# A change to a kernel

A Trainium2 kernel in Tile. Each change is traced through the code before it is run; then its result is given, and at the end why.

## The inputs

From the reference program:

~~~python
kernel_name = 'mk_gnn_preln_d1_gnn_r8_ca77dd'
_drawn_inputs = setup_inputs
def setup_inputs(seed: int=0):
    np.random.seed(seed)
    _w = jnp.asarray
    def _rec_inputs():
        import jax
        import jax.numpy as jnp
        _gk = jax.random.key(seed)
        x = -0.000202 + 1 * jax.random.normal(jax.random.fold_in(_gk, 1), (6250, 128), jnp.float32)
        src = jax.random.randint(jax.random.fold_in(_gk, 2), (200000,), 0, 6250, jnp.int32)
        dst = jnp.minimum((6250 * jax.random.uniform(jax.random.fold_in(_gk, 3), (200000,)) ** 2.0).astype(jnp.int32), 49999)
        _o = jnp.argsort(dst, stable=True)
        src = src[_o]
        dst = dst[_o]
        edge_attr_20 = jax.random.uniform(jax.random.fold_in(_gk, 11), (200000, 20), jnp.float32, 0.0, 1)
        edge_weight1 = jax.random.uniform(jax.random.fold_in(_gk, 13), (200000, 1), jnp.float32, 0.0, 1)
        return (x, src, dst, edge_attr_20, edge_weight1)
    x, src, dst, edge_attr_20, edge_weight1 = _rec_inputs()
    def _L0_gnn_setup():
        import jax, jax.numpy as jnp
        import numpy as np
        N_ATOMS = 6250
        N_PAIRS = 200000
        F = 128
        NF = 128
        RBF = 20
        LOG2 = float(np.log(2.0))
        def shifted_softplus(x):
            return jax.nn.softplus(x) - LOG2
        key = jax.random.key(seed)
        ks = jax.random.split(key, 12)
        inv = lambda n: 1.0 / np.sqrt(n)
        return {'atomic_embedding': jax.random.normal(ks[0], (N_ATOMS, F), jnp.float32), 'pair_indices': jax.random.randint(ks[1], (2, N_PAIRS), 0, N_ATOMS, jnp.int32), 'f_ij': jax.random.uniform(ks[2], (N_PAIRS, RBF), jnp.float32), 'f_ij_cutoff': jax.random.uniform(ks[3], (N_PAIRS, 1), jnp.float32), 'W_in': jax.random.normal(ks[4], (F, NF), jnp.float32) * inv(F), 'W_f1': jax.random.normal(ks[5], (RBF, NF), jnp.float32) * inv(RBF), 'b_f1': jnp.zeros((NF,), jnp.float32), 'W_f2': jax.random.normal(ks[6], (NF, NF), jnp.float32) * inv(NF), 'b_f2': jnp.zeros((NF,), jnp.float32), 'W_o1': jax.random.normal(ks[7], (NF, F), jnp.float32) * inv(NF), 'b_o1': jnp.zeros((F,), jnp.float32), 'W_o2': jax.random.normal(ks[8], (F, F), jnp.float32) * inv(F), 'b_o2': jnp.zeros((F,), jnp.float32)}
    _L0_gnn_all = _L0_gnn_setup()
    _L0_gnn_in = {k: v for k, v in _L0_gnn_all.items() if k in ('W_in', 'W_f1', 'b_f1', 'W_f2', 'b_f2', 'W_o1', 'b_o1', 'W_o2', 'b_o2')}
    del _L0_gnn_all
    return {'x': x, 'src': src, 'dst': dst, 'edge_attr_20': edge_attr_20, 'edge_weight1': edge_weight1, 'L0_gnn_W_in': _L0_gnn_in['W_in'], 'L0_gnn_W_f1': _L0_gnn_in['W_f1'], 'L0_gnn_b_f1': _L0_gnn_in['b_f1'], 'L0_gnn_W_f2': _L0_gnn_in['W_f2'], 'L0_gnn_b_f2': _L0_gnn_in['b_f2'], 'L0_gnn_W_o1': _L0_gnn_in['W_o1'], 'L0_gnn_b_o1': _L0_gnn_in['b_o1'], 'L0_gnn_W_o2': _L0_gnn_in['W_o2'], 'L0_gnn_b_o2': _L0_gnn_in['b_o2']}
def setup_inputs(seed=0):
    import zlib
    import numpy as np
    out = dict(_drawn_inputs(seed))
    spreads = {'L0_gnn_b_f1': (0.0, 0.1),
     'L0_gnn_b_f2': (0.0, 0.1),
     'L0_gnn_b_o1': (0.0, 0.1),
     'L0_gnn_b_o2': (0.0, 0.1)}
    factors = {}
    for name, (base, spread) in spreads.items():
        noise = np.random.default_rng([zlib.crc32(name.encode()), seed]).standard_normal(out[name].shape)
        drawn = base * np.exp(spread * noise) if base else spread * noise
        out[name] = jnp.asarray(drawn.astype(out[name].dtype))
    for name, factor in factors.items():
        out[name] = (out[name] * factor).astype(out[name].dtype)
    return out
~~~

## The kernel

This version passes the check below. Parts that the changes do not touch are left out, as marked.

~~~python
from contextlib import ExitStack
import concourse.bass as bass
import concourse.tile as tile
from concourse import mybir
from concourse._compat import with_exitstack
F32 = mybir.dt.float32
BF16 = mybir.dt.bfloat16
I32 = mybir.dt.int32
I16 = mybir.dt.int16
F16 = mybir.dt.float16
AF = mybir.ActivationFunctionType
ALU = mybir.AluOpType
AX = mybir.AxisListType
PSUM = bass.MemoryType.PSUM
DRAM = bass.MemoryType.DRAM
SP = mybir.EngineType.SP
EPS = 1e-5
P = 128
SC = 1024
SEG = 512
GRP = 16
CAP = 32
OVC = 64
SLOTS = GRP * CAP + OVC
MP0 = 16
MPGAPS = (2,)
MPEND = 1
RND = 8
RKQ = 8
ULAG = 5
AT = {
    "pm": (-4, "D2"), "perm": (-3, "PE2"), "gft": (-2, "A0"), "ci": (-1, "PE2"), "ci_out": (0, "AE"), "fg_1": (-12, "A2"),
    "fg_2": (-11, "D2"), "fg_3": (-10, "A2"), "fg_4": (-9, "D2"), "fg_max": (-8, "D2"), "fg_rel": (-9, "DR"),
    "fg_oh": (-7, "D2"), "rk_group": (-11, "DR"), "rk_local": (-7, "D2"), "rk_count": (-10, "PE2"),
    "rk_own": (-9, "D0"), "rk_over": (-7, "PE2"), "rk_slot": (-6, "D1"), "v_row": (0, "PE2"),
    "hi": (-3, "A2"), "lo": (-2, "DR"), "mid": (-1, "A0"), "rem": (-1, "D2"),
    "so0": (-4, "D2"), "so1": (-2, "D2"), "so2": (-1, "DR"), "evac": (1, "DM"), "unit": (0, "PE2"),
    "stat": (-1, "DR"), "rs0": (0, "AX"), "norm": (0, "D2"), "tp": (1, "PE2"), "relu": (2, "AE"), "mm": (2, "PE1"),
    "x1": (3, "L"), "rm": (3, "D0"), "x2": (3, "A2"), "x3": (4, "DR"), "fmax": (-4, "D2"), "f1": (0, "A1"),
    "f2": (0, "D2"), "f3": (1, "A2"), "f4": (1, "D2"), "l_eq": (1, "DM"), "l_count": (2, "PE2"), "l_dup": (1, "D0"),
    "l_scan": (1, "D1"), "l_before": (1, "PE2"), "l_index": (1, "D0"), "l_id": (2, "DR"), "l_place": (4, "PE2"),
    "l_take": (1, "D0"), "l_dg": (0, "AE"), "l_same": (1, "D0"), "l_sum": (1, "PE2"), "l_copy": (1, "L"),
    "l_ji": (1, "DM"), "l_int": (4, "L"),
}
MAGIC = 12582912.0
BIG = 1024
SW = 16
LEARLY = 8
LLATE = 12
LCAP = 7
LFIRST = 3
LREST = 36
PREP_GAP = 9
TAIL_AHEAD = 5
WIN = 21
WSEG = 256
HB = 64
NR = 3 * WIN
GW = 2 * WIN
FC = 21
NF = 3 * FC
KZ = NF + 1
OHR = 64
GRPR = OHR + GW
LOCR = GRPR + 1
KN = LOCR + 1
RW = KN
WNG = 11
PTB = 1
NACC = 4
FPARTS = ((0, 3), (3, 2), (5, 1))
CQ = 16
EARLY_N = 256
ZMAX = 60.0
@with_exitstack
def tile_gnn(ctx: ExitStack, tc: tile.TileContext, x, fB, fG, dstT, cT, srcT, srcr, srci, dstr, win_, wf1, wfg, wf2, b1c,
             bias, bo1c, wo1, wo2, consts, ident, out, n_edges):
    nc = tc.nc
    N = out.shape[0]
    NP = x.shape[0]
    NB, RB, BE = fB.shape
    EP = NB * BE
    KF = 6 * RB
    K1 = KF + 3
    FE = RB * BE // P
    NSC = EP // SC
    HALF = NSC // 2
    NCH = -(-n_edges // P)
    NQ = -(-NCH // 4)
    NPT = NP // P
    S = plan(NQ, NP)
    items, itL, itG, itV = S["items"], S["L"], S["G"], S["V"]
    NT = len(items)
    groups = node_groups(NP)
    tgroups = [(g * 512, min(4, (NP - g * 512) // P)) for g in range(-(-NP // 512))]
    NG = len(groups)
    caps = S["caps"]
    ACC_R = NP + P
    GN = NP // GRP
    ZR = 10 if ACC_R % 10 == 0 else 1
    K1_END, K2_END, K3_END = 2, 24, 170
    Z2, Z3 = [0, 1, 1, 2, 2, 3, 3, 4, 4, 5], range(18, 58, 4)
    NGQ, NS = len(itG), len(itL)
    NBL = -(-NS * SEG // BE)
    rounds, uslots, units = S["rounds"], S["uslots"], S["units"]
    LB, LE = listed(NS)
    CE = min(128, EP // P)
    CB = min(4 * NS + 64, EP // P)
    lend = itL[LE - 1]
    plain_n = {}
    for t, (kind, n) in enumerate(items):
        if kind == "V" or kind == "L" and not LB <= n < LE:
            plain_n[t] = len(plain_n)
    scat = [0] * (NT + 60)
    for t, (kind, n) in enumerate(items):
        if kind != "G":
# ... lines 117 to 127 left out
    pg = ctx.enter_context(tc.tile_pool(name="pg", bufs=2))
# ... lines 129 to 132 left out
    ps = edge.enter_context(tc.tile_pool(name="ps", bufs=2, space=PSUM))
    accs = []
    for k in range(NACC):
        a_ = dp.tile([ACC_R + LR, P], F32, name=f"acc{k}")
        accs.append(a_)
# ... lines 138 to 172 left out
    for i in range(2):
        rec_ = cp.tile([P, 4 * RKQ * RW + P - RW], BF16, name=f"rec{i}")
        recs.append(rec_)
# ... lines 176 to 339 left out
    def load_g(m):
# ... lines 341 to 343 left out
        _, (reg,) = nc.values_load_multi_w_load_instructions(
            base_i[pp:pp + 1, hh, 2 * j:2 * j + 1], engines=[SP], min_val=0, max_val=caps[s],
            skip_runtime_bounds_check_because="clamped on the chip to [0, top]")
        nc.sync.dma_start(t_[OHR:OHR + GW], tab[bass.ds(reg * 3, 3 * GW), :].rearrange("(n k) f -> n k f", k=3))
        wng[m] = t_
    def load_pair(s):
        pp, hh = s % HALF, s // HALF
        top = caps[s]
# ... lines 352 to 360 left out
        _, regs = nc.values_load_multi_w_load_instructions(
            base_i[pp:pp + 1, hh, 0:4], engines=[SP], min_val=0, max_val=top,
            skip_runtime_bounds_check_because="clamped on the chip to [0, top]")
# ... lines 364 to 367 left out
    def z_ops(t):
        kind, n = items[t]
        z = ps.tile([P, 512], F32, tag="A", name="z", bufs=2)
# ... lines 371 to 377 left out
    def ci_pe(t):
# ... lines 379 to 383 left out
        if items[t][0] == "G":
            del gft[t]
    def ci_out(t):
        kind, n = items[t]
        ct = st[t].pop("ct")
        if kind == "G":
# ... lines 390 to 405 left out
    def s1_oh(t):
        kind, n = items[t]
# ... lines 408 to 420 left out
    def s1_eq(t):
        if t not in plain_n:
            return
        kind, n = items[t]
        eq = wk.tile([P, 4, P], F32, tag="eq", name="eq", bufs=2)
        st[t]["eq"] = eq
        if kind == "V":
# ... lines 428 to 560 left out
    def xg_ops(t):
        kind, n = items[t]
# ... lines 563 to 571 left out
        if kind == "G":
# ... lines 573 to 584 left out
        W = ps.tile([P, 4, P], F32, tag="A", name="W", bufs=2)
# ... lines 586 to 589 left out
    def front(t):
        a, b = t - 1, t + 1
        fast = xg_ops(b) if b < NT else []
        low = b >= NT or items[b][0] != "L" or items[b][1] % 2
        zs = z_ops(b) if b < NT else []
        bias = bias_ops(a, low) if 0 <= a < NT else []
        if b < NT and items[b][0] != "L":
# ... lines 597 to 612 left out
    def s2_copy(t):
        kind, n = items[t]
        xc = wk.tile([P, 4, P], F32, tag="xc", name="xc")
        for c in range(4):
# ... lines 617 to 620 left out
            if kind == "V" and (2 * c + 2) * OVC > OVC * min(RKQ, NGQ - RKQ * n):
# ... lines 622 to 629 left out
    def s2_m(t):
        kind, n = items[t]
        if kind == "G":
            r, j = divmod(n, RND)
            if j == 0:
                mrs[r] = pg.tile([P, 4, RND, P], F32, tag="mr", name="mr")
# ... lines 636 to 644 left out
    def s3_pe(t):
# ... lines 646 to 649 left out
        for h in range(2):
# ... lines 651 to 654 left out
            st[t]["p"].append(pp)
# ... lines 656 to 661 left out
    def s3_idx(t):
        if t not in plain_n:
            return
        kind, n = items[t]
        s = st[t]["s"]
        jf = sp_.tile([P, 4], F32, tag="jf", name="jf")
        if kind == "V":
# ... lines 669 to 711 left out
    def rank_group(r):
# ... lines 713 to 721 left out
        G = wk.tile([P, 4 * RKQ, GRP], BF16, tag="G", name="G", bufs=1)
        nc.vector.tensor_tensor(G[:, :nc4], iot[:, :GRP].unsqueeze(1).to_broadcast(n),
                                cnt.unsqueeze(2).to_broadcast(n), op=ALU.is_equal)
        rk[r] = {"G": G[:, :nc4], "n": nc4, "srcf": srcf, "cnt": cnt}
# ... lines 726 to 738 left out
    def rank_count(r):
        n = rk[r]["n"]
        t = ps.tile([P, 512], F32, tag="B", name="rkp", bufs=4)
        before_me(t[:, :n * GRP], rk[r]["G"].rearrange("p x g -> p (x g)"), GRP, own=True)
# ... lines 743 to 746 left out
        nc.vector.tensor_reduce(rank, rk[r]["ps"][:, :n * GRP].rearrange("p (x g) -> p x g", g=GRP), axis=AX.X,
                                op=ALU.max)
# ... lines 749 to 801 left out
    def part_hi(r, s):
        n = len(rounds[r])
        pts[r, s] = wk.tile([P, 3, RND, P], BF16, tag="pt", name="ptm", bufs=PTB)
        nc.scalar.copy(pts[r, s][:, 0, :n], mrs[r][:, s, :n])
    def part_lo(r, s):
        n = len(rounds[r])
        v = mrs[r][:, s, :n]
        nc.vector.tensor_tensor(v, v, pts[r, s][:, 0, :n], op=ALU.subtract)
    def part_mid(r, s):
        n = len(rounds[r])
        nc.scalar.copy(pts[r, s][:, 1, :n], mrs[r][:, s, :n])
    def part_rem(r, s):
        n = len(rounds[r])
        nc.vector.tensor_tensor(pts[r, s][:, 2, :n], mrs[r][:, s, :n], pts[r, s][:, 1, :n], op=ALU.subtract)
    sos = {}
    def unit_oh(r, s, h):
        n = len(rounds[r])
# ... lines 819 to 823 left out
    def unit_pe(r, s):
        ts = []
        for g in range(4):
            t = ps.tile([P, 512], F32, tag="B", name="un", bufs=4)
            ts.append(t)
        n = len(rounds[r])
        for j in range(n):
            for k in range(3):
                for g in range(4):
                    v = slice(g * CAP, (g + 1) * CAP)
                    nc.tensor.matmul(ts[g][:, :GN], pts[r, s][v, k, j], sos[r, s, j][v],
                                     start=(j == 0 and k == 0), stop=(j == n - 1 and k == 2))
        un[r, s] = ts
# ... lines 837 to 844 left out
    def s3_scatter(t):
        kind, n = items[t]
        if kind == "G":
# ... lines 848 to 880 left out
    with tc.manual_schedule():
# ... lines 882 to 885 left out
        for i in range(3):
            ft_ = cp.tile([P, SC], BF16, name=f"ft{i}")
            fts.append(ft_)
# ... lines 889 to 995 left out
        for i in range(2):
            m_ = cp.tile([P, 4, 132], F32, name=f"m{i}")
            nc.vector.tensor_copy(m_[:, :, 128:129], wgt.unsqueeze(1).to_broadcast([P, 4, 1]))
            ms.append(m_)
# ... lines 1000 to 1006 left out
        def at(i, point, fn, *a):
            hooks.setdefault((i, point), []).append((fn, a))
# ... lines 1009 to 1034 left out
            t_ = pg.tile([HALF, 2, SEG], I32, tag="mr", name="half")
# ... lines 1036 to 1175 left out
        for r in range(NV):
# ... lines 1177 to 1193 left out
            assert k <= i + AT["pm"][0]
# ... lines 1195 to 1212 left out
        for w in range((LE - LB) // SW):
            for g in range(4):
                n = LB + SW * (w - 1) + 4 * g
                i = itL[n] + 2 if w else 6 + 2 * g
                while w and (i not in isg or i in units):
# ... lines 1218 to 1227 left out
            assert i + 1 <= itL[LB + SW * w] + 1, (w, i)
# ... lines 1229 to 1247 left out
        for r, us in enumerate(uslots):
            for s, k in enumerate(us):
                for h in range(3):
                    d, point = AT[f"so{h}"]
                    at(max(k + d, us[s - 1]) if s else k + d, point, unit_oh, r, s, h)
# ... lines 1253 to 1265 left out
        for i in range(max(NT + 7, uslots[-1][-1] + 2, r0_at + 2, lend + 30)):
# ... lines 1267 to 1310 left out
            if 0 <= i - 2 < NT and items[i - 2][0] == "L" and i - 2 not in plain_n:
                s3_scatter(i - 2)
            run(i, "S")
        assert not hooks, hooks.keys()
# ... lines 1315 to 1320 left out
    fps = ps.tile([1, 8], F32, tag="A", name="fps", bufs=2)
# ... lines 1322 to 1371 left out
            z = ps.tile([P, P], F32, tag="A", name="fz", bufs=2)
# ... lines 1373 to 1380 left out
            W = ps.tile([P, P], F32, tag="A", name="fW", bufs=2)
# ... lines 1382 to 1434 left out
            tl[g]["z"] = z
        def t_ln(g):
            w = tgroups[g][1] * P
            z = tl[g]["z"]
            e = tk.tile([P, 512], F32, tag="e", name="te")
            nc.scalar.activation(e[:, :w], z[:, :w], AF.Abs, bias=bo1_sb)
            nc.scalar.activation(e[:, :w], e[:, :w], AF.Exp, scale=-1.0)
            l = tk.tile([P, 512], F32, tag="l", name="tl")
            nc.scalar.activation(l[:, :w], e[:, :w], AF.Ln, bias=half, scale=0.5)
            tl[g]["l"] = l
        def t_act(g):
            w = tgroups[g][1] * P
            a = tk.tile([P, 512], F32, tag="a", name="ta")
            nc.vector.scalar_tensor_tensor(a[:, :w], tl[g]["z"][:, :w], nbo1, tl[g]["l"][:, :w], op0=ALU.max,
                                           op1=ALU.add)
            tl[g]["act"] = a
        def t_y(g):
            y = pt.tile([P, 4, P], F32, tag="y", name="ty")
            for t in range(tgroups[g][1]):
                nc.tensor.matmul(y[:, t, :], tl[g]["act"][:, t * P:(t + 1) * P], wo2_sb, start=True, stop=True)
            tl[g]["y"] = y
        def t_out(g):
            o, T = tgroups[g]
            w = T * P
            y = tk.tile([P, 4, P], F32, tag="yo", name="yo")
            nc.vector.tensor_tensor(y[:, :T], tl[g]["y"][:, :T], xl[g][:, :T], op=ALU.add)
            if N - o >= w:
                nc.sync.dma_start(rows(out, o, T), wide(y[:, :T], T))
            else:
                n = min(T, 2)
                for h in range(T // n):
                    b = o + h * n * P
                    full, rest = divmod(min(max(N - b, 0), n * P), n)
                    if full:
                        nc.sync.dma_start(out[b:b + full * n, :].rearrange("(p t) f -> p t f", t=n),
                                          y[:full, h * n:(h + 1) * n])
                    if rest:
                        nc.sync.dma_start(out[b + full * n:b + full * n + rest, :].rearrange("(p t) f -> p t f", p=1),
                                          y[full:full + 1, h * n:h * n + rest])
            del tl[g]
        for g in range(min(TAIL_AHEAD, TG)):
            for k in (1, 2, 3):
                t_load(g, k)
        for j in range(-1, TG + 4):
            if TAIL_AHEAD <= j + TAIL_AHEAD < TG:
                for k in (1, 2, 3):
                    t_load(j + TAIL_AHEAD, k)
            if j + 1 < TG:
                t_sum1(j + 1)
                t_sum2(j + 1)
            if 0 <= j < TG:
                t_tp(j)
            if 0 <= j - 1 < TG:
                t_cp(j - 1)
                t_z(j - 1)
            if 0 <= j - 3 < TG:
                t_act(j - 3)
                t_y(j - 3)
            if 0 <= j - 1 < TG:
                t_ln(j - 1)
            if 0 <= j - 4 < TG:
                t_out(j - 4)
def sorted_quads(nq):
    qs, q = [], MP0
    while q < nq - MPEND:
        qs.append(q)
        q += MPGAPS[(len(qs) - 1) % len(MPGAPS)]
    return qs[:len(qs) - (nq - len(qs)) % 2]
def listed(ns):
    k = (ns - LEARLY - LLATE) // SW
    b = (ns - LLATE - SW * k) // 4 * 4
    return b, b + SW * k
def clear(i, busy, n=1):
    while any(i + k in busy for k in range(n)):
        i += 1
    return i
def node_groups(n):
    first = min(EARLY_N, n)
    return [(0, first // P)] + [(o, min(2, (n - o) // P)) for o in range(first, n, 256)]
def plan(nq, np_):
    qs = sorted_quads(nq)
    kind = {q: m for m, q in enumerate(qs)}
    items, L, G, V = [], [], [], []
    due = None
    for q in range(nq):
        if q in kind:
            G.append(len(items))
            items.append(("G", kind[q]))
            if len(G) % RKQ == 0 or len(G) == len(qs):
                due = len(G)
        else:
            L.append(len(items))
            items.append(("L", len(L) - 1))
            if due:
                V.append(len(items))
                items.append(("V", len(V) - 1))
                due = None
    assert len(L) % 2 == 0 and len(V) == -(-len(G) // RKQ)
    rounds = [G[r:r + RND] for r in range(0, len(G), RND)]
    grouped, used, uslots, end = set(G), set(), [], 0
    for r, ts in enumerate(rounds):
        a = ts[-1] + ULAG
        last = r == len(rounds) - 1
        step = 3 if last else (rounds[r + 1][-1] - ts[-1]) / 4
        us = []
        for s in range(4):
            i = max(a + int(s * step), end + (3 if last else 4))
            while i in V or not last and i < len(items) - 3 and i + 3 in grouped:
                i += 1
            end = i
            used.add(i)
            us.append(i)
        uslots.append(us)
    groups = node_groups(np_)
    prep = {g: clear(7 + PREP_GAP * (g - 1), used, 2) - 1 for g in range(1, len(groups))}
    def ready(i):
        return min([groups[g][0] for g in prep if prep[g] + AT["x3"][0] >= i], default=np_)
    ns2 = len(L) // 2
    caps = [ready(L[2 * p] - 5 if p > 1 else 0) - WIN for p in range(ns2)]
    caps += [ready(G[m] - 3) - GW for m in range(0, len(G), 2)]
    return {"items": items, "L": L, "G": G, "V": V, "rounds": rounds, "uslots": uslots, "units": used, "prep": prep,
            "caps": caps}
def _layout(inputs):
    import numpy as np
    p = "L0_gnn_"
    x = np.asarray(inputs["x"])
    src, dst = np.asarray(inputs["src"]), np.asarray(inputs["dst"])
    f, c = np.asarray(inputs["edge_attr_20"]), np.asarray(inputs["edge_weight1"])
    n, e = x.shape[0], src.shape[0]
    rb = f.shape[1]
    be = 4 * SC
    np_ = -(-n // P) * P
    ep = -(-e // be) * be
    pad = ep - e
    xp = np.pad(x, ((0, np_ - n), (0, 0)))
    fp = np.pad(f, ((0, pad), (0, 0)))
    srcp = np.concatenate([src, (np.arange(pad) * (n // P) % n).astype(src.dtype)])
    dstp = np.pad(dst, (0, pad), mode="edge")
    n_sc = ep // SC
    nch = -(-e // P)
    nq = -(-nch // 4)
    pl = plan(nq, np_)
    mq = sorted_quads(nq)
    order = [q for q in range(nq) if q not in mq] + mq + list(range(nq, ep // SEG))
    ns, ng = nq - len(mq), len(mq)
    edges = (np.array(order)[:, None] * SEG + np.arange(SEG)).reshape(-1)
    fp, srcp, dstp = fp[edges], srcp[edges], dstp[edges]
    cp = np.pad(c[:, 0], (0, pad))[edges]
    g0, g1 = ns * SEG, (ns + ng) * SEG
    caps = np.array(pl["caps"] + [np_ - 2 * WIN] * (n_sc - len(pl["caps"])), np.float32)
    lane = np.arange(P)
    con = np.zeros((P, 28), np.float32)
    con[:, 0] = lane % HB // 3
    con[:, 1] = np.power(3.0, 63.0 - lane)
    con[:, 2] = 2.0 * con[:, 1]
    con[:, 3] = np_ + lane
    con[:, 4] = 0.5
    con[:, 13] = lane
    con[:, 14] = np_ // GRP // 2 - con[:, 3]
    con[:6 * rb, 15] = 1.0 / 6
    con[6 * rb:6 * rb + 3, 15] = 1.0 / 3
    for h in range(2):
        rows = np.arange(h * (n_sc // 2), (h + 1) * (n_sc // 2))
        con[:n_sc // 2, 5 + h] = caps[rows]
        con[:n_sc // 2, 16 + h] = rows >= ns // 2
        con[:n_sc // 2, 18 + h] = WIN * (rows >= ns // 2)
    con[:2 * FC, 21] = 1.0
    con[:FC, 22] = 1.0
    con[NF, 21:23] = 1.0
    con[[FC - 1, 2 * FC - 1, NF - 1], 23] = 1.0
    con[LOCR, 24] = con[LOCR, 25] = 1.0
    con[GRPR, 25] = np_ // GRP
    part = np.array([0, 0, 0, 1, 1, 2])
    for r in range(6 * rb + 3):
        con[r, 7 + (part[r // rb] if r < 6 * rb else r - 6 * rb)] = 1.0
    for r in range(3):
        con[r, 10 + r] = con[HB + r, 10 + r] = 1.0
    idt = np.eye(P).astype(np.float32)
    wf1, bf1 = np.asarray(inputs[p + "W_f1"]), np.asarray(inputs[p + "b_f1"])
    return {
        "x": xp,
        "fB": fp.reshape(-1, be, rb).transpose(0, 2, 1),
        "fG": np.concatenate([fp, cp[:, None]], 1)[g0:g1].reshape(-1, P, rb + 1).transpose(1, 0, 2).reshape(P, -1),
        "dstT": dstp[g0:g1].reshape(-1, P).T,
        "cT": cp.reshape(-1, P).T,
        "srcT": srcp.reshape(-1, P).T,
        "srcr": srcp.reshape(-1, SC),
        "srci": srcp.reshape(-1, 2, P).transpose(0, 2, 1).reshape(-1, SC),
        "dstr": dstp.reshape(-1, SC),
        "win": np.asarray(inputs[p + "W_in"]),
        "wf1": np.concatenate([wf1] * 6 + [bf1[None]] * 3, 0),
        "wfg": np.concatenate([wf1, np.zeros((1, P), np.float32)] * 3 + [bf1[None]], 0),
        "wf2": np.asarray(inputs[p + "W_f2"]),
        "b1c": bf1.reshape(-1, 1),
        "bias": np.stack([np.asarray(inputs[p + "b_f2"]), np.asarray(inputs[p + "b_o2"])]),
# ... lines 1630 to 1635 left out
def kernel(**inputs):
# ... lines 1637 to 1642 left out
    for name, a in _layout(inputs).items():
        a = np.ascontiguousarray(a)
        arrays[f"in_{name}_dram"] = a
        args.append(nc.dram_tensor(f"in_{name}_dram", a.shape, mybir.dt.from_np(a.dtype), kind="ExternalInput").ap())
    args.append(nc.dram_tensor("out_0_dram", (n_nodes, P), F32, kind="ExternalOutput").ap())
# ... lines 1648 to 1651 left out
~~~

## The check

Each version is built for the chip and then run in the instruction-level simulator with its race detector on. The run must end, and the outputs must be finite and agree with the reference within bounds. A version can fail by a data race, a semaphore race, a deadlock, NaN or inf, wrong values, a read of memory that it has not written, or a refusal by the build. The simulator fills memory that was never written with NaN and refuses most reads of bytes that still belong to an earlier tile. Tile gives a tile its slot at its first write; tiles of one tag take their slots in the order in which the code first writes them, while other ready work may be reordered; a deadlock over slots is found when the kernel is built.

## Change 1, to the kernel above

~~~diff
--- before.py
+++ after.py
@@ -28,6 +28,9 @@
 RND = 8
 RKQ = 8
 ULAG = 5
+UGAP = 4
+USTEP = 4
+ULAST = 3
 AT = {
     "pm": (-4, "D2"), "perm": (-3, "PE2"), "gft": (-2, "A0"), "ci": (-1, "PE2"), "ci_out": (0, "AE"), "fg_1": (-12, "A2"),
     "fg_2": (-11, "D2"), "fg_3": (-10, "A2"), "fg_4": (-9, "D2"), "fg_max": (-8, "D2"), "fg_rel": (-9, "DR"),
@@ -1515,35 +1518,40 @@
     qs = sorted_quads(nq)
     kind = {q: m for m, q in enumerate(qs)}
     items, L, G, V = [], [], [], []
-    due = None
+    due = 0
     for q in range(nq):
         if q in kind:
             G.append(len(items))
             items.append(("G", kind[q]))
             if len(G) % RKQ == 0 or len(G) == len(qs):
-                due = len(G)
+                due += 1
         else:
             L.append(len(items))
             items.append(("L", len(L) - 1))
-            if due:
+            while due:
                 V.append(len(items))
                 items.append(("V", len(V) - 1))
-                due = None
+                due -= 1
+    while due:
+        V.append(len(items))
+        items.append(("V", len(V) - 1))
+        due -= 1
     assert len(L) % 2 == 0 and len(V) == -(-len(G) // RKQ)
     rounds = [G[r:r + RND] for r in range(0, len(G), RND)]
-    grouped, used, uslots, end = set(G), set(), [], 0
+    used, uslots, end = set(), [], 0
     for r, ts in enumerate(rounds):
         a = ts[-1] + ULAG
-        last = r == len(rounds) - 1
-        step = 3 if last else (rounds[r + 1][-1] - ts[-1]) / 4
+        top = rounds[r + 2][0] + 1 if r + 2 < len(rounds) else None
+        step = min(USTEP, (top - a) / 3) if top is not None else ULAST if r == len(rounds) - 1 else USTEP
         us = []
         for s in range(4):
-            i = max(a + int(s * step), end + (3 if last else 4))
-            while i in V or not last and i < len(items) - 3 and i + 3 in grouped:
+            i = max(a + int(s * step), end + (UGAP if r < len(rounds) - 1 else ULAST))
+            while i in V:
                 i += 1
             end = i
             used.add(i)
             us.append(i)
+        assert top is None or us[-1] <= top, (r, us, top)
         uslots.append(us)
     groups = node_groups(np_)
     prep = {g: clear(7 + PREP_GAP * (g - 1), used, 2) - 1 for g in range(1, len(groups))}
~~~

### Trace

1. Hunks, in order.
 - Hunk 1 adds `UGAP = 4`, `USTEP = 4` and `ULAST = 3`. No tile is touched.
 - Hunk 2, first part: `due` becomes a counter, a `while due` loop emits V items, and a second loop drains after the last quad. This touches `items`, `L`, `G` and `V`.
 - Hunk 2, second part: `uslots` gets a new `step`, a `top` and an assert, and loses the test `i + 3 in grouped`. Through `used` it reaches `prep` and `caps`, and through `uslots` every hook of `unit_oh`, `part_*` and `unit_pe`, PSUM tag `B` (4 slots), and tags `pt` (1 slot) and `mr` (2 slots).

2. Sizes. 200000 edges give NCH = 1563 and NQ = 391; NP = 49·128 = 6272. `sorted_quads(391)` yields q = 16, 18, …, 388, which is 187 quads. 391 − 187 = 204 is even, so none is dropped. So there are 187 G, 204 L, 24 rounds (the last with 3 G) and 24 V; NT = 415.

3. Does the counter alter the item order? Every G quad is followed by an L quad, because the gap is 2. `due` is therefore 0 or 1 when an L arrives, and `while due` appends one V, as before. At the 187th G it becomes 1, quad 389 is L, and V follows. The drain loop makes no trip. G_m sits at 16 + 2m + m//8, round r's V at 32 + 17r, and the last V at 413. `len(V) == -(-len(G) // RKQ)` gives 24 = 24. The order is identical.

4. The slots by hand, r = 0: ts[-1] = 30 and a = 35. `top` = rounds[2][0] + 1 = 51, and step = min(4, 16/3) = 4. The slots are 35, 39, 43, 47; 47 ≤ 51 holds. Old: step 4.25 gave 35, 39, 43, then 47 was refused because 50 is a G, so 48. For r = 10 the new slots are 205, 209, 213, 217 with top 221. For r = 21 they are 392, 396, 400, 404 with top 408. The previous round's end + 4 is 34 + 17r, below a.

5. The tail. r = 22: `top` is None and step = 4. a = 409; 413 is a V so 414; then 418 and 422. The old step of 1.75 gave the same through `end + 4`. r = 23: 425, 428, 431, 434 in both. So the whole change is that the fourth unit of rounds 0 to 21 runs at 47 + 17r instead of 48 + 17r.

6. Does `pt`, one slot, still turn over? `part_hi` has offset −3 and `unit_pe` offset 0. The third unit is at 43 and the fourth's `hi` now at 44, after the third's matmuls. Slots 35, 39 and 43 already use this spacing of 4. The next round's `hi` is at 49, after 47. The order of first writes against last reads holds.

7. One-hots: `at(max(k + d, us[s - 1]) ...)` puts the fourth `so0` at max(43, 43) = 43, the relation that the second and third units already had (39 − 4 = 35). The next round's first `so0` is at 48, now past the previous unit at 47. No one-hot is asked for earlier relative to its preceding unit than elsewhere.

8. `mr`, two slots: `mrs[r]` is given up before round r+2 allocates in `s2_m` for the G at 50 + 17r. The last reader, `part_rem` at offset −1, moves from 47 to 46. That relaxes the reuse. Are the data there? Round r's last G is at 30 + 17r, and the first unit at 35 + 17r is unmoved; the fourth reads the same tile later than that.

9. What did `i + 3 in grouped` keep apart? `perm` has offset −3 at point PE2, and `gft` −2 at A0. If they hang on G items, which the name `gft` and `del gft[t]` suggest, `perm` of the G at 50 now shares PE2 of iteration 47 with the unit, which takes all four `B` slots. Can that lock? `perm`'s body and tag are left out.

10. Suppose `perm` takes `B`. If its hook is first, the unit's fourth tile waits for `gft`, a ScalarE copy at A0 of 48; that copy needs `perm` and not the unit. If the unit is first, `perm` waits for `evac` at DM of 48 on VectorE, which needs only the unit directly; a cycle would need VectorE work queued ahead of that `evac` to need later TensorE work. `with tc.manual_schedule():` keeps TensorE's instructions in the written order, so a stalled unit does hold everything behind it. The placement of PE2 and DM among the other work is left out, so a cycle is possible but not shown. A race does not follow: the slot release makes the wait.

11. `prep` uses `clear(..., used, 2)`. Modulo 17 the units move from {1, 5, 9, 14} to {1, 5, 9, 13}. Start 97 now gives 99 (98 is used), 115 gives 116 instead of 117, and 133 gives 133 instead of 134. Others are unchanged; e.g. 52 → 53, 88 → 88, 214 → 214. Spacing around them is 11, 9, 8, 9, 8, 9; a spacing of 8 (117 → 125) existed before. `tp` and `mm` still avoid unit iterations.

12. `caps` follows `prep`: group 11 (nodes from 2816) is ready two items later, so loads near item 101 are capped lower, at 2816 − 21 for the L pair and 2816 − 42 for the G pair. Node need at quad 97 is about 6250·(97/391)² = 385. The clamp does not bite. `_layout` calls the same `plan`, so the constants match the kernel.

13. The list placement `while w and (i not in isg or i in units)`: with `listed(204)` = (16, 192), starts `itL[n] + 2` are 2 or 10 modulo 17. If `isg` holds the G positions and the loop steps down, the results are 16 and 7 modulo 17 (1 and 9 for the two starts before the first unit), neither 13 nor 14. For g = 3 and w > 0 the loop ends at i = 7 + 34w, and the assert bound is 17 + 34w on the later `i` that it tests. No assert moves.

14. `assert not hooks`: the loop's limits come from NT, `uslots[-1]`, `r0_at` and `lend`, the first two unchanged. Rank placement is left out; its printed assert compares k with `i + AT["pm"][0]`, and slots 47 against 48 lie near the end of that window.

15. Weighing. Items, tail and tiles are unchanged, and one unit per round moves one iteration earlier, with spacing that other units already use. Wrong values and unwritten reads have no path. The riskiest new contact is `unit_pe` with `perm` over the `B` slots at 47 + 17r; what speaks for it is that the two releases, `gft` at A0 and `evac` at DM, each directly need only their own producer. A slot deadlock in the build is the residual risk, as the removed test guarded exactly that coincidence. The forecast is a pass.

Verdict before the run: it passes the check (chance of passing: 64 in 100).

### Result

The version passed the check.

## Why change 1 passed

A near version deadlocked:

~~~text
DeadlockException: Deadlock detected!
Tile mr_4302 (needed by I-4303, InstTensorTensor from kernel.py::636) is waiting for a slot of tag 'mr' (without tag= or offset=, a tile's tag is its name) of pool 'pg' (bufs=2); all of that tag's slots are held by mr_1744, mr_2823.
Tile W_4328 (needed by I-4341, InstMatmult from kernel.py::588) is waiting for a slot of tag 'A' of pool 'ps' (bufs=2); all of that tag's slots are held by W_4258, z_4327.
If the tiles on a line above must be live at the same time, raise bufs= for their tag or give some of them another tag.
  line 1648, in kernel: with tile.TileContext(nc) as tc:
~~~

From that version to this one:

~~~diff
--- before.py
+++ after.py
@@ -24,9 +24,12 @@
 SLOTS = GRP * CAP + OVC
 MP0 = 16
-MPGAPS = (2, 2, 2, 2, 2, 2, 2, 1)
+MPGAPS = (2,)
 MPEND = 1
 RND = 8
 RKQ = 8
 ULAG = 5
+UGAP = 4
+USTEP = 4
+ULAST = 3
 AT = {
     "pm": (-4, "D2"), "perm": (-3, "PE2"), "gft": (-2, "A0"), "ci": (-1, "PE2"), "ci_out": (0, "AE"), "fg_1": (-12, "A2"),
@@ -1516,5 +1519,5 @@
     kind = {q: m for m, q in enumerate(qs)}
     items, L, G, V = [], [], [], []
-    due = None
+    due = 0
     for q in range(nq):
         if q in kind:
@@ -1522,27 +1525,32 @@
             items.append(("G", kind[q]))
             if len(G) % RKQ == 0 or len(G) == len(qs):
-                due = len(G)
+                due += 1
         else:
             L.append(len(items))
             items.append(("L", len(L) - 1))
-            if due:
+            while due:
                 V.append(len(items))
                 items.append(("V", len(V) - 1))
-                due = None
+                due -= 1
+    while due:
+        V.append(len(items))
+        items.append(("V", len(V) - 1))
+        due -= 1
     assert len(L) % 2 == 0 and len(V) == -(-len(G) // RKQ)
     rounds = [G[r:r + RND] for r in range(0, len(G), RND)]
-    grouped, used, uslots, end = set(G), set(), [], 0
+    used, uslots, end = set(), [], 0
     for r, ts in enumerate(rounds):
         a = ts[-1] + ULAG
-        last = r == len(rounds) - 1
-        step = 3 if last else (rounds[r + 1][-1] - ts[-1]) / 4
+        top = rounds[r + 2][0] + 1 if r + 2 < len(rounds) else None
+        step = min(USTEP, (top - a) / 3) if top is not None else ULAST if r == len(rounds) - 1 else USTEP
         us = []
         for s in range(4):
-            i = max(a + int(s * step), end + (3 if last else 4))
-            while i in V or not last and i < len(items) - 3 and i + 3 in grouped:
+            i = max(a + int(s * step), end + (UGAP if r < len(rounds) - 1 else ULAST))
+            while i in V:
                 i += 1
             end = i
             used.add(i)
             us.append(i)
+        assert top is None or us[-1] <= top, (r, us, top)
         uslots.append(us)
     groups = node_groups(np_)
~~~

The code's rule: tag `mr` in `pg` has `bufs=2`, so round r's last `part_rem` must not be queued behind the `mr` allocation of round r+2. `part_rem` is VectorE work, and `with tc.manual_schedule():` keeps that engine's instructions in the written order. The write that takes the `mr` slot, line 636, is left out; the message calls it an InstTensorTensor and does not name its engine, which is likely VectorE too.

Near version: `MPGAPS` ending in 1 makes the first G items of rounds 0, 1 and 2 items 16, 31 and 47. With step (46 − 30)/4 = 4, the old loop puts round 0's units at 36, 40, 45 and 50. The test `i + 3 in grouped` moves 35 to 36 and 44 to 45, and a V at 49 moves the last. The final `part_rem` therefore lies at 49, although round 2's first G is 47. The message shows `mr_4302`, needed by an InstTensorTensor, waiting while `mr_1744` and `mr_2823` hold both slots; likely these are three consecutive rounds. The `W_4328` line is likely the jam behind it.

Here `MPGAPS = (2,)` puts that G at 50 and the units at 35, 39, 43 and 47, with the last `part_rem` at 46. `assert top is None or us[-1] <= top` holds with 47 against 51. The kernel before the change had the old loop but this same spacing: its last unit was at 48, also below 51. The new loop with the near spacing would give 47 against 48; not run.

On a chip. No chip run of this version is shown, and a pass in the simulator leaves that open.

The trace in hindsight. The forecast was right. Step 4, with the slots and `top`, and step 8, with the two `mr` slots and the last reader moving from 47 to 46, decided it. Step 15 names contact between `unit_pe` and `perm` over the `B` slots as the main risk; the near run instead jammed on `mr`, and its message names no tag `B`.

Step 15 is false in "one unit per round moves one iteration earlier": rounds 0 to 21 move, and rounds 22 and 23 do not, as step 5 had it. Step 5's "the whole change" holds for `uslots` only: by steps 11 and 12, three `prep` starts and some `caps` move as well. The recounted slots, tops and `prep` starts hold.

Steps 9 and 10 (body of `perm`), the `isg` part of step 13 and the rank remark in step 14 rest on left-out lines. The pass settles that no slot deadlock arises there in the build.

To carry over. When a change moves the slots of grouped work or the spacing of its rounds, compare the last reader of round r's two-slot tile with the first allocation of round r+2 on the same in-order queue, including every push by skip conditions.
